# A change to a kernel

A Trainium2 kernel in raw Bass. Each change is traced through the code before it is run; then its result is given, and at the end why.

## The inputs

The reference program's inputs, by name, type and shape:

~~~text
x: float32 [16, 112, 256]
ctx_1024: float32 [16, 375, 256]
L0_attn_Wq: float32 [256, 256]
L0_attn_bq: float32 [256]
L0_attn_Wk: float32 [256, 256]
L0_attn_bk: float32 [256]
L0_attn_Wv: float32 [256, 256]
L0_attn_bv: float32 [256]
L0_attn_Wo: float32 [256, 256]
L0_attn_bo: float32 [256]
L0_attn_relpos_table: float32 [128, 256]
L0_attn_ln_gamma: float32 [256]
L0_attn_ln_beta: float32 [256]
L0_attn_Wrk: float32 [256, 256]
L0_attn_brk: float32 [256]
L0_attn_Wrq: float32 [256, 256]
L0_attn_brq: float32 [256]
L0_xattn_Wq: float32 [256, 256]
L0_xattn_Wk: float32 [256, 256]
L0_xattn_Wv: float32 [256, 256]
L0_xattn_gru_wih: float32 [768, 256]
L0_xattn_gru_whh: float32 [768, 256]
L0_xattn_gru_bih: float32 [768]
L0_xattn_gru_bhh: float32 [768]
L0_xattn_slot_norm_w: float32 [256]
L0_xattn_input_norm_w: float32 [256]
L0_ffn_w_gate: float32 [704, 256]
L0_ffn_w_up: float32 [704, 256]
L0_ffn_w_down: float32 [256, 704]
~~~

## The kernel

This version passes the check below. Parts that the changes do not touch are left out, as marked.

~~~python
from contextlib import ExitStack
import concourse.bass as bass
from concourse import mybir
F32 = mybir.dt.float32
I32 = mybir.dt.int32
ALU = mybir.AluOpType
ACT = mybir.ActivationFunctionType
AX = mybir.AxisListType
P = 128
B, S, D = 16, 112, 256
NH, HD, WIN = 16, 16, 128
M_CTX = 375
# ... lines 13 to 36 left out
def after(eng, sem, count):
    if not (isinstance(count, int) and count <= 0):
        eng.wait_ge(sem, count)
def wait_apart(eng, settled, sem, count):
    if isinstance(count, int):
        after(eng, sem, count)
    else:
        count = eng.to_reg(count)
        eng.wait_ge(*settled)
        eng.wait_ge(sem, count)
def steps(eng, n, body, head=1, tail=0):
    for i in range(head):
        body(i)
    with eng.Fori(head, n - tail) as i:
        body(i)
    for i in range(n - tail, n):
        body(i)
def by_pairs(eng, step):
    for b in range(6):
        step(b, b % 2)
    with eng.Fori(3, B // 2 - 2) as n:
        step(2 * n, 0)
        step(2 * n + 1, 1)
    for b in range(B - 4, B):
        step(b, b % 2)
def exists(b):
    return not isinstance(b, int) or 0 <= b < B
# ... lines 64 to 82 left out
def quantise(eng, q, src, done, count, i, before=None):
    if i:
        eng.wait_ge(before or done, count)
# ... lines 86 to 124 left out
def project(nc, a, ident, qk_T, v_tok, rel_T, head_mask, q_scr):
    PAIR = 2 * S
    NP = B // 2
    with ExitStack() as ctx:
# ... lines 129 to 154 left out
        s_x = [sem(f"x_in_{i}") for i in range(2)]
# ... lines 156 to 172 left out
        def _(sp):
            def load(i, slot):
                sp.dma_start(x_in[:, slot], a["x"][bass.ds(2 * i, 2)].rearrange("b s d -> s b d")).then_inc(s_x[slot], 16)
# ... lines 176 to 181 left out
            def two(n):
                for u in range(2):
                    sp.wait_ge(s_tr, 2 * n + u + 1)
                    load(2 * n + u + 2, u)
                    store(2 * n + u)
            steps(sp, NP // 2 - 1, two)
# ... lines 188 to 210 left out
        def _(act):
# ... lines 212 to 233 left out
            def pairs(n):
                for u in range(2):
                    i = 2 * n + u
                    act.wait_ge(s_tr, i + 1)
                    after(act, s_mm, i - 1)
                    act.copy(x_T[:, u].rearrange("p k b s -> p (k b s)"), tr_ps[:, u, 0:2 * PAIR]).then_inc(s_te, 1)
            steps(act, NP // 2, pairs)
        @block.tensor
        def _(pe):
# ... lines 243 to 260 left out
            def turn(i, u, count):
                pe.wait_ge(s_x[u], 16 * count)
                after(pe, s_te, i - 1)
# ... lines 264 to 268 left out
            def multiply(i, u):
                pe.wait_ge(s_te, i + 1)
                after(pe, s_qke, i)
# ... lines 272 to 275 left out
                after(pe, s_ve, i)
# ... lines 277 to 281 left out
            def pairs(n, last=False):
                turn(2 * n + 1, 1, n + 1)
                multiply(2 * n, 0)
                if not last:
# ... lines 286 to 288 left out
            with pe.Fori(1, NP // 2 - 1) as n:
                pairs(n)
            pairs(NP // 2 - 1, last=True)
        @block.vector
        def _(dve):
# ... lines 294 to 319 left out
            steps(dve, NP, pairs)
def attend(nc, ident, qk_T, v_tok, rel_T, head_mask, q_scr, o_tok):
# ... lines 322 to 324 left out
    with ExitStack() as ctx:
# ... lines 326 to 365 left out
        def _(dve):
            def spreads(half, base, which):
                src = qk_T[:, 2 * which:2 * which + 2].rearrange("p f (b t) -> p f b t", b=B)[:, half]
                for c in range(NC):
                    g = base + c
                    after(dve, s_rm, g - 3)
# ... lines 372 to 375 left out
            def add(t, b, u):
                dve.wait_ge(s_log, t + 1)
                after(dve, s_pt, t - 1)
# ... lines 379 to 385 left out
            def neg_max(t, u):
                dve.wait_ge(s_max, t + 1)
                after(dve, s_exp, t - 1)
                dve.tensor_scalar(neg_top[:, u], top[:, u], -scale, None, ALU.mult).then_inc(s_neg, 1)
            def norm(t, b, half, u):
                dve.wait_ge(s_pv, t + 1)
                after(dve, s_o, t - 1)
# ... lines 393 to 397 left out
            def half_(half):
# ... lines 399 to 409 left out
                def two(n, last=False):
                    t = t0 + 2 * n
                    logits(t + 3, 2 * n + 3, 1)
                    norm(t, 2 * n, half, 0)
                    if not last:
                        logits(t + 4, 2 * n + 4, 0)
                    norm(t + 1, 2 * n + 1, half, 1)
                steps(dve, NT // 2 - 2, two)
                two(NT // 2 - 2, last=True)
# ... lines 419 to 423 left out
        def _(act):
# ... lines 425 to 434 left out
            def evac(t, u):
                act.wait_ge(s_pt, t + 1)
                after(act, s_pv, t - 1)
                act.copy(prob_T[:, u].rearrange("s (k h) j -> s k (h j)", k=2), pt_ps[0:S, :, 0:4 * S]).then_inc(s_pte, 1)
            for half in range(2):
# ... lines 440 to 447 left out
                def two(n):
                    for u in range(2):
                        evac(t0 + 2 * n + u, u)
                        expo(t0 + 2 * n + 2 + u, u)
                steps(act, NT // 2 - 1, two)
# ... lines 453 to 455 left out
        def _(pool):
# ... lines 457 to 459 left out
            def stage(t, b, u):
                wait_apart(pool, (s_one, 2 * HH), s_log, t - 1)
                pool.tensor_copy(lhs[0:S, u], c2p[:, :, bass.ds(b * HH, HH)].rearrange("s i h -> s h i")).then_inc(s_stage, 1)
            for half in range(2):
# ... lines 464 to 470 left out
                def two(n):
                    for u in range(2):
                        stage(t0 + 2 * n + u, 2 * n + u, u)
                steps(pool, NT // 2, two)
        @block.sync
        def _(sp):
            def rows(t, b, half, u):
                after(sp, s_log, t - 1)
# ... lines 479 to 481 left out
            for half in range(2):
                def two(n):
                    for u in range(2):
                        rows(half * NT + 2 * n + u, 2 * n + u, half, u)
                steps(sp, NT // 2, two)
        @block.tensor
        def _(pe):
            def relative(base, which, half):
                for c in range(NC):
                    g = base + c
                    pe.wait_ge(s_sp, g + 1)
                    after(pe, s_re, g - 3)
# ... lines 494 to 499 left out
            def logits(t, u, count):
                pe.wait_ge(s_stage, t + 1)
                pe.wait_ge(s_rows[u], 32 * count)
                after(pe, s_add, t - 1)
# ... lines 504 to 507 left out
            def turn(t, u):
                pe.wait_ge(s_exp, t + 1)
                after(pe, s_pte, t)
# ... lines 511 to 513 left out
            def values(t, b, half, u):
                pe.wait_ge(s_pte, t + 1)
                after(pe, s_o, t - 1)
# ... lines 517 to 520 left out
            for half in range(2):
# ... lines 522 to 533 left out
                def two(n, last=False):
                    turn(t0 + 2 * n + 1, 1)
                    logits(t0 + 2 * n + 3, 1, half0 + n + 2)
                    values(t0 + 2 * n, 2 * n, half, 0)
                    turn(t0 + 2 * n + 2, 0)
                    if not last:
                        logits(t0 + 2 * n + 4, 0, half0 + n + 3)
                    values(t0 + 2 * n + 1, 2 * n + 1, half, 1)
                steps(pe, NT // 2 - 2, two)
                two(NT // 2 - 2, last=True)
# ... lines 544 to 557 left out
def join_and_fold(nc, a, ident, x_tok, x_T, w):
    NG = 6
    with ExitStack() as ctx:
        def sb(name, shape, dt=F32):
            return ctx.enter_context(nc.sbuf_tensor(name, shape, dt))
        def ps(name, shape):
            return ctx.enter_context(nc.psum_tensor(name, shape, F32))
        def sem(name):
            return ctx.enter_context(nc.semaphore(name))
        wo = sb("wo", [P, KT, D])
        bo = sb("bo_row", [S, D])
        wih = sb("wih", [P, NG, D])
        whh = sb("whh", [P, NG, D])
        wq = sb("slot_wq", [P, KT, D])
        wk = sb("slot_wk", [P, KT, D])
        wv = sb("slot_wv", [P, KT, D])
        wih_T = sb("wih_T", [P, KT, 3 * D])
        slot_w = sb("slot_w", [P, KT])
        in_w = sb("in_w", [P, KT])
        in_row = sb("in_row", [P, D])
        bih = sb("bih", [P, NG])
        bhh = sb("bhh", [P, NG])
        neg_half = sb("neg_half", [S, 1])
        x_in = sb("x_again", [S, 2, D])
        o_st = sb("o_staged", [S, 2, D])
        o_T = sb("o_T", [P, 2, KT, S])
        y = sb("y", [S, 2, D])
        y_n = sb("y_normed", [S, 2, D])
        st = sb("y_stats", [S, 2, 6])
        mv = sb("y_mean_var", [S, 2, 2])
        rs = sb("y_rstd", [S, 2, 1])
        f_ps = ps("f_ps", [P, 3, 512])
        ot_ps = ps("ot_ps", [P, 512])
        y_ps = ps("y_ps", [P, 2, 512])
        yt_ps = ps("yt_ps", [P, 512])
        banks = (f_ps[:, 0:2], y_ps)
        s_w = sem("join_weights_in")
        s_tw = sem("gate_and_score_weights_in")
        s_fw = sem("fold_weights_in")
        s_rw = sem("row_weights_in")
        s_f = sem("fold_multiplied")
        s_fs = sem("scores_folded")
        s_fe = sem("fold_evacuated")
        s_fb = sem("fold_biases")
        s_c = sem("join_constants")
        s_x = [sem(f"x_again_in_{i}") for i in range(2)]
        s_st = sem("o_staged_done")
        s_ot = sem("o_transposed")
        s_ote = sem("o_T_ready")
        s_y = sem("wo_multiplied")
        s_xb = sem("x_plus_bo")
        s_ya = sem("y_added")
        s_bn = sem("y_stats_done")
        s_mv = sem("y_mean_var_done")
        s_rs = sem("y_rstd_done")
        s_var = sem("y_var_eps")
        s_yn = sem("y_normed_ready")
        s_cp = sem("x_tok_written")
        s_yt = sem("y_transposed")
        s_yte = sem("x_T_written")
        block = ctx.enter_context(nc.Block())
        @block.sync
        def _(sp):
            def load(b, u):
                sp.dma_start(x_in[:, u], a["x"][b]).then_inc(s_x[u], 16)
            sp.dma_start(wih[:, :, :], a["xgru_wih"].rearrange("(k p) n -> p k n", p=P)).then_inc(s_tw, 16)
            sp.dma_start(wq[:, :, :], a["xWq"].rearrange("(k p) n -> p k n", p=P)).then_inc(s_tw, 16)
            for t, v in ((slot_w[:, :], a["xslot_norm_w"]), (in_row[:, :], row(a["in_row"], P))):
                sp.dma_start(t, v).then_inc(s_rw, 16)
            load(0, 0)
            load(1, 1)
            sp.dma_start(wo[:, :, :], a["Wo"].rearrange("(k p) n -> p k n", p=P)).then_inc(s_w, 16)
            sp.dma_start(bo[:, :], row(a["bo"], S)).then_inc(s_w, 16)
            with sp.Fori(0, B // 2 - 1) as n:
                for u in range(2):
                    sp.wait_ge(s_ya, 2 * n + u + 1)
                    load(2 * n + u + 2, u)
        @block.gpsimd
        def _(pool):
            pool.memset(neg_half[:, :], -0.5).then_inc(s_c, 1)
            pool.memset(w.ones[:, :], 1.0).then_inc(s_c, 1)
            pool.wait_ge(s_c, 1)
            def power(b, u):
                pool.wait_ge(s_var, b + 1)
                pool.tensor_tensor(rs[:, u], rs[:, u], neg_half[:, :], ALU.pow).then_inc(s_rs, 1)
# ... lines 643 to 657 stand in the diff
            act.dma_start(wk[:, :, :], a["xWk"].rearrange("(k p) n -> p k n", p=P)).then_inc(s_tw, 16)
            act.dma_start(wv[:, :, :], a["xWv"].rearrange("(k p) n -> p k n", p=P)).then_inc(s_fw, 16)
            act.dma_start(in_w[:, :], a["xinput_norm_w"]).then_inc(s_fw, 16)
            act.dma_start(bih[:, :], a["xgru_bih"]).then_inc(s_fw, 16)
            act.dma_start(bhh[:, :], a["xgru_bhh"]).then_inc(s_fw, 16)
            for k in range(KT):
                for i, dst in enumerate((wih_T, w.gh)):
                    act.wait_ge(s_f, 2 * k + i + 1)
                    act.copy(dst[:, k].rearrange("p (n m) -> p n m", n=2), banks[i][:, :, 0:3 * P]).then_inc(s_fe, 1)
            act.wait_ge(s_fw, 4 * 16)
            for k in range(KT):
                act.wait_ge(s_f, 5 + k)
                act.activation(w.gx[:, k].rearrange("p (n m) -> p n m", n=2), banks[k][:, :, 0:3 * P], ACT.Copy,
                               scale=in_w[:, k:k + 1]).then_inc(s_fe, 1)
            def stage(b, u):
                wait_apart(act, (s_fw, 4 * 16), s_ot, b - 1)
                act.copy(o_st[:, u], x_tok[:, b]).then_inc(s_st, 1)
            def one(b, u):
                act.wait_ge(s_ot, b + 1)
                after(act, s_y, b - 1)
                act.copy(o_T[:, u].rearrange("p k s -> p (k s)"), ot_ps[:, 0:KT * S]).then_inc(s_ote, 1)
# ... lines 679 to 701 stand in the diff
            dve.wait_ge(s_fw, 4 * 16)
            dve.tensor_tensor(w.b_rz[:, :], bih[:, 0:4], bhh[:, 0:4], ALU.add).then_inc(s_fb, 1)
            dve.tensor_scalar(w.b_hn[:, :], bhh[:, 4:6], 0.5, None, ALU.mult).then_inc(s_fb, 1)
            dve.tensor_copy(w.b_in[:, :], bih[:, 4:6]).then_inc(s_fb, 1)
            dve.wait_ge(s_fb, 1)
            dve.tensor_scalar(w.b_rz[:, :], w.b_rz[:, :], 0.5, None, ALU.mult).then_inc(s_fb, 1)
            dve.wait_ge(s_rw, 32)
            dve.wait_ge(s_fs, 1)
            for k in range(KT):
# ... lines 711 to 718 stand in the diff
                dve.wait_ge(s_y, b + 1)
                dve.tensor_tensor(y[:, u], y_ps[0:S, u, 0:D], x_in[:, u], ALU.add).then_inc(s_ya, 1)
                dve.wait_ge(s_ya, b + 1)
                dve.bn_stats(st[:, u], y[:, u]).then_inc(s_bn, 1)
                wait_apart(dve, (s_w, 32), s_bn, b + 1)
                dve.bn_aggr(mv[:, u], st[:, u]).then_inc(s_mv, 1)
                dve.wait_ge(s_mv, b + 1)
                dve.tensor_scalar(rs[:, u], mv[:, u, 1:2], LN_EPS, None, ALU.add).then_inc(s_var, 1)
            def finish(b, u):
                dve.wait_ge(s_rs, b + 1)
# ... lines 729 to 748 stand in the diff
            for k in range(KT):
                for i, src in enumerate((wih, whh)):
                    after(pe, s_fe, 2 * k + i - 1)
                    for j in range(NG):
                        mm = pe.transpose(banks[i][:, j // 3, (j % 3) * P:(j % 3 + 1) * P], src[:, j, k * P:(k + 1) * P], ident[:, :])
                    mm.then_inc(s_f, 1)
                if k == 0:
                    for kq in range(KT):
                        for e in range(KT):
                            mm = pe.matmul(f_ps[:, 2, kq * D:(kq + 1) * D], wq[:, e, kq * P:(kq + 1) * P], wk[:, e, :],
                                           start=(e == 0), stop=(e == KT - 1))
                    mm.then_inc(s_fs, 1)
            pe.wait_ge(s_fw, 4 * 16)
            for k in range(KT):
                pe.wait_ge(s_fe, 3 + k)
                for n in range(2):
                    for e in range(KT):
                        mm = pe.matmul(banks[k][:, n, 0:3 * P], wv[:, e, k * P:(k + 1) * P], wih_T[:, e, n * 3 * P:(n + 1) * 3 * P],
                                       start=(e == 0), stop=(e == KT - 1))
                mm.then_inc(s_f, 1)
            pe.wait_ge(s_w, 32)
            def turn_o(b, u):
                pe.wait_ge(s_st, b + 1)
                after(pe, s_ote, b)
                for k in range(KT):
                    mm = pe.transpose(ot_ps[:, k * S:(k + 1) * S], o_st[:, u, k * P:(k + 1) * P], ident[0:S, 0:S])
                mm.then_inc(s_ot, 1)
            def project_o(b, u):
                pe.wait_ge(s_ote, b + 1)
                after(pe, s_ya, b - 1)
                for k in range(KT):
                    mm = pe.matmul(y_ps[0:S, u, 0:D], o_T[:, u, k], wo[:, k], start=(k == 0), stop=(k == KT - 1))
                mm.then_inc(s_y, 1)
            def turn_y(b, u):
                pe.wait_ge(s_yn, b + 1)
                after(pe, s_yte, b)
                for k in range(KT):
# ... lines 786 to 807 stand in the diff
    G = B // GB
    GT = GB * S
    MT, MP = 3, M_CTX // 3
    CH = GB
    R = 3
    RMS_EPS = 1e-6
    with ExitStack() as ctx:
        def sb(name, shape, dt=F32):
            return ctx.enter_context(nc.sbuf_tensor(name, shape, dt))
        def ps(name, shape):
            return ctx.enter_context(nc.psum_tensor(name, shape, F32))
        def sem(name):
            return ctx.enter_context(nc.semaphore(name))
        cn = sb("ctx_rows", [MP, 2, GB * MT, D])
        c_T = sb("ctx_T", [P, 2, KT, GB * MT * MP])
        junk = sb("ctx_squares", [MP, CH, D])
        ssq = sb("ctx_ssq", [MP, 2, CH])
        rstd = sb("ctx_rstd", [MP, 2, CH])
        nhalf = sb("neg_halves", [MP, CH])
        eps = sb("sqrt_eps", [P, 1])
        sq = sb("h_squared", [P, KT, GT])
        rt = sb("h_rms", [P, GT])
        rsb = sb("h_scale", [P, GT])
        q_T = sb("slot_q_T", [P, KT, GT])
        ss = sb("scores", [MP, 2, MT, S])
        mx = sb("score_max", [MP, 2, MT])
        nmx = sb("score_neg_max", [MP, 2, MT])
        ex = sb("score_exp", [MP, 2, MT, S])
        sm = sb("score_sum", [MP, 2, MT])
        rsm = sb("score_rsum", [MP, 2, MT])
        at = sb("slot_attn", [MP, 2, MT, S])
        cs = sb("attn_colsum", [P, 2, S])
        up = sb("slot_update", [P, KT, GB, S])
        hn = sb("gate_hn", [P, KT, GT])
        tr = sb("gate_r", [P, KT, GT])
        tn = sb("gate_n", [P, KT, GT])
        tz = sb("gate_z", [P, KT, GT])
        dh = sb("h_minus_n", [P, KT, GT])
        q_gu = Quant(sb, "q_gu", WR, 2 * D)
        q_dn = Quant(sb, "q_dn", P, I_FF // 2)
        gate = ps("gate_ps", [P, 4, 512])
        sc = ps("score_ps", [P, 2, 512])
        u_ps = ps("update_ps", [P, 2, 512])
        s_ctx = [sem(f"ctx_in_{i}") for i in range(2)]
        s_k = sem("rounds_constants")
        s_w = sem("ffn_weights_in")
        s_qw = sem("weight_quant_chain")
        s_csq = sem("ctx_squared")
        s_cvar = sem("ctx_var")
        s_crs = sem("ctx_rstd_ready")
        s_cn = sem("ctx_normed")
        s_ct = sem("ctx_transposed")
        s_cte = sem("ctx_T_ready")
        s_sq = sem("h_squared_ready")
        s_ss = sem("h_ssq_multiplied")
        s_rt = sem("h_rms_ready")
        s_rs = sem("h_scale_ready")
        s_q = sem("q_multiplied")
        s_qe = sem("q_T_ready")
        s_hn = sem("hn_multiplied")
        s_hne = sem("hn_ready")
        s_sc = sem("scores_multiplied")
        s_ssc = sem("scores_scaled")
        s_mx = sem("score_max_ready")
        s_nm = sem("score_neg_max_ready")
        s_ex = sem("score_exp_ready")
        s_rsm = sem("score_rsum_ready")
        s_at = sem("attn_ready")
        s_up = sem("update_multiplied")
        s_c1 = sem("colsum_eps")
        s_c2 = sem("colsum_inverse")
        s_upe = sem("update_ready")
        s_r = sem("r_multiplied")
        s_re = sem("r_ready")
        s_xn = sem("xn_multiplied")
        s_rh = sem("r_hn_ready")
        s_xne = sem("n_sum_ready")
        s_n = sem("n_ready")
        s_d = sem("h_minus_n_ready")
        s_z = sem("z_multiplied")
# ... lines 888 to 891 left out
        def all_rounds(eng, one):
            with eng.Fori(0, G // 2) as gg:
                for c in range(2 * R):
                    one(6 * gg + c, 2 * gg + c // R, c // R, c % R)
# ... lines 896 to 899 left out
        def _(sp):
# ... lines 901 to 906 left out
            with sp.Fori(0, G // 2) as gg:
# ... lines 908 to 929 left out
        def _(act):
            def chunk(n, v, k, u, count):
                act.wait_ge(s_ctx[v], 16 * count)
                after(act, s_crs, n - 1)
# ... lines 934 to 947 left out
            def one(rd, g, v, r):
                h = h_of(g)
                wait_apart(act, (s_k, 2), s_h, 2 * rd + KT)
                act.activation(sq[:, :, :], h, ACT.Square).then_inc(s_sq, 1)
                act.wait_ge(s_q, rd + 1)
                act.copy(q_T[:, :, :], gate[:, 1:3, 0:GT]).then_inc(s_qe, 1)
                act.wait_ge(s_ss, rd + 1)
                act.activation(rt[:, :], sc[:, 1, 0:GT], ACT.Sqrt, bias=eps[:, :]).then_inc(s_rt, 1)
                for k in range(KT):
                    act.wait_ge(s_hn, 2 * rd + k + 1)
                    act.activation(hn[:, k], gate[:, 3 if k == 0 else 0, 0:GT], ACT.Identity, scale=0.5,
                                   bias=w.b_hn[:, k:k + 1]).then_inc(s_hne, 1)
                for b in range(GB):
                    act.wait_ge(s_nm, GB * rd + b + 1)
                    for j in range(MT):
                        ins = act.activation(ex[:, b % 2, j], ss[:, b % 2, j], ACT.Exp,
                                             bias=nmx[:, b % 2, j:j + 1], accum_out=sm[:, b % 2, j:j + 1])
                    ins.then_inc(s_ex, 1)
                for k in range(KT):
                    act.wait_ge(s_r, 2 * rd + k + 1)
                    act.activation(tr[:, k], gate[:, 1 + k, 0:GT], ACT.Tanh, scale=0.5, bias=w.b_rz[:, k:k + 1]).then_inc(s_re, 1)
                chunk(rd + 3, 1 - v, r, (3 * v + r + 1) % 2, loads(v))
                for k in range(KT):
                    act.wait_ge(s_xne, 2 * rd + k + 1)
                    act.activation(tn[:, k], tn[:, k], ACT.Tanh, bias=w.b_in[:, k:k + 1]).then_inc(s_n, 1)
                for k in range(KT):
                    act.wait_ge(s_z, 2 * rd + k + 1)
                    act.activation(tz[:, k], sc[:, k, 0:GT], ACT.Tanh, scale=0.5,
                                   bias=w.b_rz[:, 2 + k:3 + k]).then_inc(s_ze, 1)
                turned(rd + 3, 1 - v, r)
            with act.Fori(0, G // 2) as gg:
                def loads(v):
                    return gg + 1 + v
                for c in range(2 * R):
                    one(6 * gg + c, 2 * gg + c // R, c // R, c % R)
        @block.vector
        def _(dve):
# ... lines 985 to 994 left out
            def one(rd, g, v, r, gg):
# ... lines 996 to 1056 left out
            with dve.Fori(0, G // 2) as gg:
                for c in range(2 * R):
                    one(6 * gg + c, 2 * gg + c // R, c // R, c % R, gg)
        @block.tensor
        def _(pe):
# ... lines 1062 to 1069 left out
            for k in range(R):
                after(pe, s_cte, 2 * k)
# ... lines 1072 to 1077 left out
            def one(rd, g, v, r):
# ... lines 1079 to 1138 left out
            all_rounds(pe, one)
def feed_forward(nc, ident, x_tok, x_T, w_gu, w_dn, out):
# ... lines 1141 to 1145 left out
    with ExitStack() as ctx:
# ... lines 1147 to 1208 left out
        def _(sp):
            def two(n):
                for u in range(2):
                    b = 2 * n + u
                    sp.wait_ge(s_o, b + 1)
                    sp.dma_start(out[b], o_st[:, u]).then_inc(s_out[u], 16)
            with sp.Fori(0, B // 2) as n:
                two(n)
# ... lines 1217 to 1219 left out
        def _(pool):
# ... lines 1221 to 1228 left out
            def scale_x(b, u):
# ... lines 1230 to 1232 left out
                after(pool, s_tx, b - 1)
                pool.tensor_tensor(blocks(xq[:, u]), blocks(qx[u].y[:, :]), over(qx[u].scale, S, qx[u].nb), ALU.mult).then_inc(s_xq, 1)
            def scale_h(b, u):
                quantise(pool, qh[u], None, s_ph, H_STEPS * (b + 1), H_STEPS, before=s_qh)
                pool.wait_ge(s_ph, b + 1)
                after(pool, s_th, b - 1)
# ... lines 1239 to 1243 left out
            def step(b, u):
                if exists(b + 2):
                    scale_x(b + 2, u)
                if exists(b + 3):
                    pow2(b + 3, 1 - u)
                if exists(b - 2):
                    pow3(b - 2, u)
                scale_h(b, u)
            by_pairs(pool, step)
# ... lines 1253 to 1255 left out
        def _(act):
            def stage(b, u):
                wait_apart(act, (s_c, 1), s_ts, b - 1)
                act.copy(st[:, u], x_T[:, :, bass.ds(b * S, S)]).then_inc(s_st, 1)
            def xq_out(b, u):
                act.wait_ge(s_tx, b + 1)
                after(act, s_gu, b - 1)
                act.copy(xq_T[:, u].rearrange("p k s -> p (k s)"), xq_ps[:, 0:KT * S]).then_inc(s_xe, 1)
            def silu(b, u):
                act.wait_ge(s_gu, b + 1)
                after(act, s_hh, b - 1)
                act.activation(sg[:, u, 0:512], gu_ps[0:S, 0, :], ACT.Silu)
                act.activation(sg[:, u, 512:I_FF], gu_ps[0:S, 1, 0:I_FF - 512], ACT.Silu).then_inc(s_sg, 1)
            def hq_out(b, u):
                act.wait_ge(s_th, b + 1)
                after(act, s_dn, b - 1)
# ... lines 1272 to 1274 left out
            stage(0, 0)
            stage(1, 1)
# ... lines 1277 to 1288 left out
            stage(2, 0)
            def step(b, u):
                silu(b, u)
                if exists(b + 1):
                    xq_out(b + 1, 1 - u)
                if exists(b + 3):
                    stage(b + 3, 1 - u)
                if exists(b - 2):
                    hq_out(b - 2, u)
            by_pairs(act, step)
# ... lines 1299 to 1301 left out
        def _(dve):
            def start(i, b, u, s_in, y, sums, s_y, stat, mv, rs, s_v):
                if i == 0:
                    dve.wait_ge(s_in, b + 1)
                    dve.tensor_tensor(y[:, u], sums[0:S, 0:D], x_tok[:, b], ALU.add).then_inc(s_y, 1)
                elif i == 1:
                    dve.wait_ge(s_y, 3 * b + 1)
                    dve.bn_stats(stat[:, u], y[:, u]).then_inc(s_y, 1)
                elif i == 2:
                    wait_apart(dve, (s_ts, 1), s_y, 3 * b + 2)
                    dve.bn_aggr(mv[:, u], stat[:, u]).then_inc(s_y, 1)
                else:
                    dve.wait_ge(s_y, 3 * b + 3)
                    dve.tensor_scalar(rs[:, u], mv[:, u, 1:2], LN_EPS, None, ALU.add).then_inc(s_v, 1)
# ... lines 1316 to 1319 left out
            def end2(b, u):
# ... lines 1321 to 1323 left out
                after(dve, s_xq, b - 1)
# ... lines 1325 to 1330 left out
            def quant_h(i, b, u):
                if i == 0:
                    dve.wait_ge(s_hh, b + 1)
                    after(dve, s_hq, b - 1)
                quantise(dve, qh[u], hh[:, u], s_qh, H_STEPS * b + i, i)
            def end3(b, u):
                dve.wait_ge(s_p3, b + 1)
                if isinstance(b, int):
                    after(dve, s_out[u], 16 * (b // 2))
# ... lines 1340 to 1350 left out
            def step(b, u):
                hidden(b, u)
                if exists(b + 2):
                    end2(b + 2, u)
                if exists(b - 3):
                    end3(b - 3, 1 - u)
                for i in range(QK):
                    if i < H_STEPS:
                        quant_h(i, b, u)
                    if exists(b + 2) and i < X_STEPS:
                        quant_x(i, b + 2, u)
                for i in range(4):
                    if exists(b + 3):
                        start2(i, b + 3, 1 - u)
                    if exists(b - 2):
                        start3(i, b - 2, u)
            by_pairs(dve, step)
# ... lines 1368 to 1373 left out
        def _(pe):
            def turn_s(b, u):
                pe.wait_ge(s_st, b + 1)
                if isinstance(b, int) and b < 2:
                    after(pe, s_y2, b)
# ... lines 1379 to 1383 left out
            def turn_x(b, u):
                pe.wait_ge(s_xq, b + 1)
                pe.wait_ge(s_y2, 3 * min(b + 1, B - 1) + 1 if isinstance(b, int) else 3 * b + 4)
# ... lines 1387 to 1389 left out
            def gate_up(b, u):
                pe.wait_ge(s_xe, b + 1)
                after(pe, s_hh, b)
# ... lines 1393 to 1396 left out
            def turn_h(b, u):
                pe.wait_ge(s_hq, b + 1)
                after(pe, s_he, b)
# ... lines 1400 to 1403 left out
            def down(b, u):
                pe.wait_ge(s_he, b + 1)
                after(pe, s_y3, 3 * (b - 2) + 1 if exists(b - 2) else 0)
# ... lines 1407 to 1411 left out
            for i in range(2):
                for k in range(KT):
                    for half in range(2):
                        n = (i * KT + k) * 2 + half
                        after(pe, s_we, n - 1)
# ... lines 1417 to 1429 left out
            def step(b, u):
                if exists(b + 2):
                    turn_s(b + 2, u)
                if exists(b - 3):
                    down(b - 3, 1 - u)
                gate_up(b, u)
                if exists(b + 1):
                    turn_x(b + 1, 1 - u)
                if exists(b - 2):
                    turn_h(b - 2, u)
            by_pairs(pe, step)
# ... lines 1441 to 1470 left out
~~~

## The check

Each version is built for the chip and then run in the instruction-level simulator with its race detector on. The run must end, and the outputs must be finite and agree with the reference within bounds. A version can fail by a data race, a semaphore race, a deadlock, NaN or inf, wrong values, a read of memory that it has not written, or a refusal by the build. The simulator fills memory that was never written with NaN and refuses most reads of bytes that still belong to an earlier tile. The race detector takes semaphore waits and drains, with what follows from them, as order. Queue order serves between TensorE's matmuls and transposes, except in the row-tile case below; on another engine it does not order a compute instruction's write after an earlier compute instruction's read, whatever the distance. It also counts as data races, when nothing orders them, two engines on one PSUM bank and 32-partition quadrant, reads included; two matmuls from different row tiles of one tiling mode into one bank and quadrant; and two Pool instructions in which different Q7 cores both read or both write the same 16 partitions, the cores being counted from each operand's start partition. A wait on an engine's compute instruction covers its earlier compute instructions. Most reads of SBUF or PSUM bytes last written under another tensor's name are refused, padding included.

## Change 1, to the kernel above

~~~diff
--- before.py
+++ after.py
@@ -643,15 +643,12 @@
             def write(b, u):
                 wait_apart(pool, (s_c, 2), s_yn, b + 1)
                 pool.tensor_copy(x_tok[:, b], y_n[:, u]).then_inc(s_cp, 1)
-            power(0, 0)
-            def two(n, last=False):
-                power(2 * n + 1, 1)
-                write(2 * n, 0)
-                if not last:
-                    power(2 * n + 2, 0)
-                write(2 * n + 1, 1)
-            steps(pool, B // 2 - 1, two)
-            two(B // 2 - 1, last=True)
+            def step(b, u):
+                power(b, u)
+                if exists(b - 1):
+                    write(b - 1, 1 - u)
+            by_pairs(pool, step)
+            write(B - 1, 1)
         @block.scalar
         def _(act):
             act.dma_start(whh[:, :, :], a["xgru_whh"].rearrange("(k p) n -> p k n", p=P)).then_inc(s_tw, 16)
@@ -679,23 +676,19 @@
             def back(b):
                 wait_apart(act, (s_fw, 4 * 16), s_yt, b + 1)
                 act.copy(x_T[:, :, bass.ds(b * S, S)], yt_ps[:, 0:KT * S].rearrange("p (k s) -> p k s", k=KT)).then_inc(s_yte, 1)
-            stage(0, 0)
-            stage(1, 1)
-            one(0, 0)
-            def two(n, last=False):
-                if not last:
-                    stage(2 * n + 2, 0)
-                one(2 * n + 1, 1)
-                if not isinstance(n, int) or n:
-                    back(2 * n - 1)
-                if not last:
-                    stage(2 * n + 3, 1)
-                    one(2 * n + 2, 0)
-                back(2 * n)
-            two(0)
-            with act.Fori(1, B // 2 - 1) as n:
-                two(n)
-            two(B // 2 - 1, last=True)
+            for b in range(3):
+                stage(b, b % 2)
+                if b < 2:
+                    one(b, b)
+            def step(b, u):
+                if exists(b + 3):
+                    stage(b + 3, 1 - u)
+                if exists(b + 2):
+                    one(b + 2, u)
+                if exists(b - 2):
+                    back(b - 2)
+            by_pairs(act, step)
+            back(B - 2)
             back(B - 1)
         @block.vector
         def _(dve):
@@ -711,8 +704,8 @@
                 dve.scalar_tensor_tensor(out=w.scores[:, k], in0=f_ps[:, 2, k * D:(k + 1) * D], scalar=slot_w[:, k:k + 1],
                                          in1=in_row[:, :], op0=ALU.mult, op1=ALU.mult).then_inc(s_fb, 1)
             dve.wait_ge(s_w, 32)
-            def xb(b, u, count):
-                dve.wait_ge(s_x[u], 16 * count)
+            def xb(b, u):
+                dve.wait_ge(s_x[u], 8 * (b - u) + 16)
                 dve.tensor_tensor(x_in[:, u], x_in[:, u], bo[:, :], ALU.add).then_inc(s_xb, 1)
             def start(b, u):
                 dve.wait_ge(s_xb, b + 1)
@@ -729,20 +722,16 @@
                 after(dve, s_yt, b - 1)
                 after(dve, s_cp, b - 1)
                 dve.tensor_scalar(y_n[:, u], y[:, u], mv[:, u, 0:1], rs[:, u], ALU.subtract, ALU.mult).then_inc(s_yn, 1)
-            xb(0, 0, 1)
-            xb(1, 1, 1)
-            start(0, 0)
-            def two(n, last=False):
-                start(2 * n + 1, 1)
-                finish(2 * n, 0)
-                if not last:
-                    xb(2 * n + 2, 0, n + 2)
-                    start(2 * n + 2, 0)
-                finish(2 * n + 1, 1)
-                if not last:
-                    xb(2 * n + 3, 1, n + 2)
-            steps(dve, B // 2 - 1, two)
-            two(B // 2 - 1, last=True)
+            xb(0, 0)
+            xb(1, 1)
+            def step(b, u):
+                start(b, u)
+                if exists(b - 1):
+                    finish(b - 1, 1 - u)
+                if exists(b + 2):
+                    xb(b + 2, u)
+            by_pairs(dve, step)
+            finish(B - 1, 1)
         @block.tensor
         def _(pe):
             pe.wait_ge(s_tw, 4 * 16)
@@ -786,22 +775,16 @@
                     mm = pe.transpose(yt_ps[:, k * S:(k + 1) * S], y_n[:, u, k * P:(k + 1) * P], ident[0:S, 0:S])
                 mm.then_inc(s_yt, 1)
             turn_o(0, 0)
+            turn_o(1, 1)
             pe.wait_ge(s_fe, 6)
-            project_o(0, 0)
-            def two(n, last=False):
-                turn_o(2 * n + 1, 1)
-                if not isinstance(n, int) or n:
-                    turn_y(2 * n - 1, 1)
-                project_o(2 * n + 1, 1)
-                if not last:
-                    turn_o(2 * n + 2, 0)
-                turn_y(2 * n, 0)
-                if not last:
-                    project_o(2 * n + 2, 0)
-            two(0)
-            with pe.Fori(1, B // 2 - 1) as n:
-                two(n)
-            two(B // 2 - 1, last=True)
+            def step(b, u):
+                project_o(b, u)
+                if exists(b + 2):
+                    turn_o(b + 2, u)
+                if exists(b - 2):
+                    turn_y(b - 2, u)
+            by_pairs(pe, step)
+            turn_y(B - 2, 0)
             turn_y(B - 1, 1)
 def rounds(nc, a, ident, x_T, w, w_gu, w_dn):
     GB = 4
~~~

### Trace

1. The hunks, in order.
- Pool: `power`/`write` move to `by_pairs`; touches `rs`, `y_n`, `x_tok`, `s_var`, `s_rs`, `s_yn`, `s_cp`.
- Act: the prologue becomes stage 0, one 0, stage 1, one 1, stage 2; step b runs `stage(b+3)`, `one(b+2)`, `back(b-2)`; touches `o_st`, `o_T`, `ot_ps`, `yt_ps`, `x_T`.
- DVE `xb`: the count becomes `8 * (b - u) + 16` on `s_x[u]`.
- DVE order: step b runs `start(b)`, `finish(b-1)`, `xb(b+2)`; touches `y`, `y_n`, `mv`, `rs`, `st`, `x_in`.
- PE: `turn_o(1, 1)` moves before `wait_ge(s_fe, 6)`; step b runs `project_o(b)`, `turn_o(b+2)`, `turn_y(b-2)`; touches `ot_ps`, `y_ps`, `yt_ps`.

2. Coverage of `by_pairs`. Static b = 0..5, the loop n = 3..5 gives b = 6..11, static b = 12..15. In the loop `exists` is true for registers; the reach there is b-2 ≥ 4 and b+3 ≤ 14, all valid. Act stages 3..15 (b ≤ 12), ones 2..15, backs 0..13, then 14 and 15. PE turn_o 2..15, turn_y 0..13, then 14, 15. DVE finish 0..14 then 15, xb 2..15. Pool writes 0..14 then 15. Slot parity: b+3 and b-1 take 1-u, b±2 take u. Each batch appears once.

3. The `xb` count. Batch 0: 16; batch 1, u=1: 16; batch 2: 32; batch 15: 8·14+16 = 128, the eighth load of slot 1. These equal the old `16 * count`. Can a second load fill the count? `load(b+2)` waits `s_ya` ≥ b+1, from `start(b)`, which follows `xb(b)`; one DMA per semaphore is in flight. `start(b)` reads `x_in` after `s_xb` ≥ b+1, so the slot is closed on both sides.

4. Deadlock? Needs per instruction: stage(b) needs turn_o(b-2); one(b) needs turn_o(b) and project_o(b-2); turn_o(b) needs stage(b) and one(b-1); project_o(b) needs one(b) and the add of start(b-2); turn_y(b) needs finish(b) and back(b-1); finish(b) needs power(b), turn_y(b-2), write(b-2).
Prologue: stage0, turn_o0, one0, stage1, turn_o1, one1 (`s_y` ≥ 0, skipped), stage2 (`s_ot` ≥ 1). `s_fe` reaches 6 from Act copies ahead of stage0.
Step b: PE project_o(b) needs one(b) from Act step b-2. Act stage(b+3) needs turn_o(b+1), PE step b-1. Act one(b+2) needs PE step b's first two items; turn_o(b+2) needs stage(b+2) and one(b+1), Act step b-1. back(b-2) needs turn_y(b-2), PE step b, which needs finish(b-2) in DVE step b-1, behind start(b-1) (project_o(b-1)), power(b-2), turn_y(b-4), write(b-4). Pool write(b-4) sits behind power(b-3), fed by start(b-3). Every edge points backwards. The tail: finish(15) needs power(15), turn_y(13), write(13); turn_y(14) needs back(13) of Act step 15. No cycle forms.

5. PSUM banks.
- `ot_ps`: turn_o(b) writes after `after(pe, s_ote, b)`, one(b) reads after `s_ot` ≥ b+1. Alternation is strict, turn_o(1) included.
- `yt_ps`: turn_y(b) waits `s_yte` ≥ b, back(b) waits `s_yt` ≥ b+1.
- `y_ps` doubles as `banks[1]`; `pe.wait_ge(s_fe, 6)` still precedes project_o(0), so the fold's last evacuation is done. Bank u: project_o(b) waits `s_ya` ≥ b-1, the add of start(b-2); the other slot is another bank.

6. Act and PE slots.
- `o_st[:, u]`: stage(b) waits `s_ot` ≥ b-1, turn_o(b-2) done; turn_o(b) waits `s_st`.
- `o_T[:, u]`: one(b) waits `s_y` ≥ b-1, project_o(b-2) done.
- `x_tok[:, b]`: write(b) follows finish(b), start(b), project_o(b), one(b), turn_o(b), stage(b) by a chain of waits.
- In the Act loop `wait_apart` receives register counts for b+3 and b-2, the form the helper is written for.

7. `y_n[:, u]`: finish(b) waits `s_yt` ≥ b-1 and `s_cp` ≥ b-1, so both readers of batch b-2 have finished. Readers wait `s_yn` ≥ b+1.

8. The riskier question: start(b) overwrites `y[:, u]`, `mv[:, u]`, `rs[:, u]`, which finish(b-2) reads on the same engine. Queue order does not order a write after an earlier read, so a wait or an explicit drain must. DVE order is start(b-1), finish(b-2), xb(b+1), start(b), as before the change in the odd case; the even case placed xb differently. start(b) waits `s_xb` ≥ b+1 and `s_y` ≥ b+1.
- `s_xb` ≥ b+1 is xb(b), issued in step b-2 after finish(b-3). It covers finish(b-3), not finish(b-2), which lies in step b-1.
- In the old order, `finish(2n)`, `xb(2n+2)`, `start(2n+2)` and `finish(2n+1)`, `xb(2n+3)` put xb(b) directly after finish(b-2), so this very wait covered it. The first line of this step understated the difference: both parities lose that cover, since xb(b) now comes a full step earlier.

9. Does `s_y` ≥ b+1 supply the order? project_o(b) waits `s_ote` ≥ b+1 and `s_ya` ≥ b-1 (add of start(b-2), before finish(b-2)). On PE it follows step b-1: turn_y(b-3), which waited `s_yn` ≥ b-2, finish(b-3). turn_y(b-2) comes after project_o(b) in step b. Through Act: one(b) is in step b-2, behind back(b-5). None of these reaches finish(b-2).

10. With numbers, b = 2. DVE: xb0, xb1, start0, xb2, start1, finish0, xb3, start2. finish0 reads `y[:, 0]`. start2 waits `s_xb` ≥ 3 (xb2, ahead of finish0) and `s_y` ≥ 3 (project_o(2); PE before it: project_o 0 and 1, turn_o 0..3, no turn_y). xb3 between them waits `s_x[1]` ≥ 32, load 3, issued after `s_ya` ≥ 2 from start1, also ahead of finish0. Then `dve.tensor_tensor(y[:, u], y_ps[0:S, u, 0:D], x_in[:, u], ALU.add)` writes `y[:, 0]` with nothing ordering it after finish0's read. xb3 raises `s_xb` to 4, but the wait asks for 3 only. No wait on `s_yn` exists on DVE. The same gap recurs at every b from 2 to 15.

11. Remaining places. After that write, `dve.wait_ge(s_ya, b + 1)` covers DVE's earlier instructions, finish(b-2) among them, so the later writes of `st`, `mv` and `rs` are ordered. power(b) waits `s_var`, finish(b) waits `s_rs`. Pool's power and write touch different tensors. No buffer, shape or operand kind is new, so space and legality are unchanged. Semaphore increments each come from one engine in fixed order.

12. Weighing. Counts, coverage and banks close, and no cycle exists. One fault stands: the write of `y[:, 0]` in start(2) is unordered against the read in finish(0), on every schedule, because the covering `xb` moved ahead of `finish`. The detector should report this write-after-read on DVE as a data race at batch 2.

Verdict before the run: it fails with a data race (chance of passing: 6 in 100).

### Result

The version failed with a data race.

~~~text
RaceCondition: Single-core race (core 0)
WRITE(y) without proper synchronization with prior op READ(y) which is DVE instruction #315, but this WRITE is only synchronized with DVE instructions through #313.
Prior Instruction I-3498 : DVE TensorScalarPtr wait:S[y_rstd_done]>=1 out=[dt.float32@y_normed_set:[[512, 112], [1, 256]]] in=[dt.float32@y_set:[[512, 112], [1, 256]], dt.float32@y_mean_var_set:[[4, 112], [1, 1]], dt.float32@y_rstd_set:[[2, 112], [1, 1]]] op0=AluOpType.subtract reverse0=False op1=AluOpType.mult reverse1=False apply_transpose=False is_tensor_scalar_addr=False is_scalar_tensor_tensor=False is_tensor_tensor_scan=False negate_second_output=False  update:S[y_normed_ready]++1
Current Instruction I-3503 : DVE TensorTensor wait:S[wo_multiplied]>=3 out=[dt.float32@y_set:[[512, 112], [1, 256]]] in=[dt.float32@y_ps_set:[[1024, 112], [1, 256]], dt.float32@x_again_set:[[512, 112], [1, 256]]] op=AluOpType.add  update:S[y_added]++1
~~~

## Why change 1 failed

Another version passed the same check. Against the failing version:

~~~diff
--- before.py
+++ after.py
@@ -710,6 +710,7 @@
             def start(b, u):
                 dve.wait_ge(s_xb, b + 1)
                 dve.wait_ge(s_y, b + 1)
+                after(dve, s_yn, b - 1)
                 dve.tensor_tensor(y[:, u], y_ps[0:S, u, 0:D], x_in[:, u], ALU.add).then_inc(s_ya, 1)
                 dve.wait_ge(s_ya, b + 1)
                 dve.bn_stats(st[:, u], y[:, u]).then_inc(s_bn, 1)
~~~

`finish(0)` (I-3498, DVE #315) reads `y[:, 0]`, and the add in `start(2)` (I-3503) overwrites it. The check states the rule: outside TensorE, queue order does not order a write after an earlier read; a wait or an explicit drain must.

The new DVE order is xb0, xb1, start0, xb2, start1, finish0, xb3, start2. `start(2)` waits `s_xb` ≥ 3, which is xb2, issued before finish0. It also waits `s_y` ≥ 3, `project_o(2)`, which PE issues before any `turn_y`. Neither wait reaches finish0. #313 is likely the `bn_aggr` of `start(1)`, covered by `dve.wait_ge(s_mv, b + 1)`.

The passing kernel has the same lines, but there `xb(b)` directly followed `finish(b-2)`, so `dve.wait_ge(s_xb, b + 1)` covered the read.

The added `after(dve, s_yn, b - 1)` waits at b = 2 for `s_yn` ≥ 1, the completion of finish0. This is a real ordering, so it cures the fault.

Harm on a chip is not settled (not run). The Trainium skill, "VectorE: DVE Perf Modes", measures stale same-engine reads after writes but does not say whether a write can overtake an earlier read.

The trace in hindsight. Steps 8 to 10 decided it, and step 10 named the exact pair and the wait `s_y` ≥ 3 that the message prints.

Step 8 holds one false clause: "as before the change in the odd case". The old order was start(b-1), finish(b-2), xb(b), start(b) in both parities; the step corrected this itself.

The other counts hold on recount: 16, 16, 32 and 128 for `s_x`, and the gap at b = 2 to 15. The message confirms the pair at b = 2 alone. The repaired version keeps the same order and passes, which agrees with step 4's finding of no cycle. The deciding steps rested on printed lines; steps 4 and 5 take `KT` = 2, whose definition is left out, when they count `s_fe` to 6. Step 11 is false in saying that each semaphore is raised from one engine: `s_tw` is raised by DMAs from both the sync and the scalar queue, which is harmless because `pe.wait_ge(s_tw, 4 * 16)` waits for all four.

To carry over. When a software pipeline in raw Bass is reordered on one engine, list for each two-slot buffer the wait that ordered the overwrite after the previous read of that slot. A wait on another instruction of the same engine covers that read only while that instruction stays behind it in the queue.
